# DLRM tower: double-buffered Gram and output row, a streamed pair of id buffers, a deeper one-hot ring, and one broadcast scratch write per subgroup

A Trainium2 kernel in raw Bass, reviewed for correctness before it was run.

## The reference

~~~python
import numpy as np
import jax
import jax.numpy as jnp
def _softmax(x, axis=-1):
    return jax.nn.softmax(x, axis=axis)
def _gelu(x):
    return jax.nn.gelu(x, approximate=True)
def _silu(x):
    return jax.nn.silu(x)
def _sigmoid(x):
    return jax.nn.sigmoid(x)
def _layernorm(x, axis=-1, eps=1e-05):
    m = jnp.mean(x, axis=axis, keepdims=True)
    v = jnp.var(x, axis=axis, keepdims=True)
    return (x - m) / jnp.sqrt(v + eps)
def _scatter_add(tgt, idx, src, axis=0):
    return tgt.at[idx].add(src)
def _segment_sum(src, seg, n):
    return jax.ops.segment_sum(src, seg, n)
kernel_name = 'mk_dlrm_tower_d1_rec_r8_3bea3f'
def setup_inputs(seed: int=0):
    np.random.seed(seed)
    _w = jnp.asarray
    def _rec_inputs():
        import jax
        import jax.numpy as jnp
        _tk = jax.random.key(seed)
        ids = jnp.stack([jax.random.randint(jax.random.fold_in(_tk, 200 + f), (2048,), 0, v, jnp.int32) for f, v in enumerate([12500, 125000, 1250, 12500, 12500, 12500, 1250, 12500, 1250, 12500, 1000, 1250, 12500, 1250, 1000, 1250, 12500, 1000, 1000, 1000, 1000, 1250, 1250, 1250, 1000, 1000])], axis=1)
        tbl_0 = 0.05 * jax.random.normal(jax.random.fold_in(_tk, 500 + 0), (12500, 128), jnp.float32)
        tbl_1 = 0.05 * jax.random.normal(jax.random.fold_in(_tk, 500 + 1), (125000, 128), jnp.float32)
        tbl_2 = 0.05 * jax.random.normal(jax.random.fold_in(_tk, 500 + 2), (1250, 128), jnp.float32)
        tbl_3 = 0.05 * jax.random.normal(jax.random.fold_in(_tk, 500 + 3), (12500, 128), jnp.float32)
        tbl_4 = 0.05 * jax.random.normal(jax.random.fold_in(_tk, 500 + 4), (12500, 128), jnp.float32)
        tbl_5 = 0.05 * jax.random.normal(jax.random.fold_in(_tk, 500 + 5), (12500, 128), jnp.float32)
        tbl_6 = 0.05 * jax.random.normal(jax.random.fold_in(_tk, 500 + 6), (1250, 128), jnp.float32)
        tbl_7 = 0.05 * jax.random.normal(jax.random.fold_in(_tk, 500 + 7), (12500, 128), jnp.float32)
        tbl_8 = 0.05 * jax.random.normal(jax.random.fold_in(_tk, 500 + 8), (1250, 128), jnp.float32)
        tbl_9 = 0.05 * jax.random.normal(jax.random.fold_in(_tk, 500 + 9), (12500, 128), jnp.float32)
        tbl_10 = 0.05 * jax.random.normal(jax.random.fold_in(_tk, 500 + 10), (1000, 128), jnp.float32)
        tbl_11 = 0.05 * jax.random.normal(jax.random.fold_in(_tk, 500 + 11), (1250, 128), jnp.float32)
        tbl_12 = 0.05 * jax.random.normal(jax.random.fold_in(_tk, 500 + 12), (12500, 128), jnp.float32)
        tbl_13 = 0.05 * jax.random.normal(jax.random.fold_in(_tk, 500 + 13), (1250, 128), jnp.float32)
        tbl_14 = 0.05 * jax.random.normal(jax.random.fold_in(_tk, 500 + 14), (1000, 128), jnp.float32)
        tbl_15 = 0.05 * jax.random.normal(jax.random.fold_in(_tk, 500 + 15), (1250, 128), jnp.float32)
        tbl_16 = 0.05 * jax.random.normal(jax.random.fold_in(_tk, 500 + 16), (12500, 128), jnp.float32)
        tbl_17 = 0.05 * jax.random.normal(jax.random.fold_in(_tk, 500 + 17), (1000, 128), jnp.float32)
        tbl_18 = 0.05 * jax.random.normal(jax.random.fold_in(_tk, 500 + 18), (1000, 128), jnp.float32)
        tbl_19 = 0.05 * jax.random.normal(jax.random.fold_in(_tk, 500 + 19), (1000, 128), jnp.float32)
        tbl_20 = 0.05 * jax.random.normal(jax.random.fold_in(_tk, 500 + 20), (1000, 128), jnp.float32)
        tbl_21 = 0.05 * jax.random.normal(jax.random.fold_in(_tk, 500 + 21), (1250, 128), jnp.float32)
        tbl_22 = 0.05 * jax.random.normal(jax.random.fold_in(_tk, 500 + 22), (1250, 128), jnp.float32)
        tbl_23 = 0.05 * jax.random.normal(jax.random.fold_in(_tk, 500 + 23), (1250, 128), jnp.float32)
        tbl_24 = 0.05 * jax.random.normal(jax.random.fold_in(_tk, 500 + 24), (1000, 128), jnp.float32)
        tbl_25 = 0.05 * jax.random.normal(jax.random.fold_in(_tk, 500 + 25), (1000, 128), jnp.float32)
        _rk = jax.random.fold_in(_tk, 7)
        r_dense_features = -0.000520686 + 1.00062 * jax.random.normal(jax.random.fold_in(_rk, 101), (2048, 128), jnp.float32)
        W_top1 = 0.0405887 * jax.random.normal(jax.random.fold_in(_tk, 801), (607, 512), jnp.float32)
        W_top2 = 0.0441942 * jax.random.normal(jax.random.fold_in(_tk, 802), (512, 256), jnp.float32)
        W_top3 = 0.0625 * jax.random.normal(jax.random.fold_in(_tk, 803), (256, 1), jnp.float32)
        b_top1 = jnp.zeros((512,), jnp.float32)
        b_top2 = jnp.zeros((256,), jnp.float32)
        return (r_dense_features, ids, tbl_0, tbl_1, tbl_2, tbl_3, tbl_4, tbl_5, tbl_6, tbl_7, tbl_8, tbl_9, tbl_10, tbl_11, tbl_12, tbl_13, tbl_14, tbl_15, tbl_16, tbl_17, tbl_18, tbl_19, tbl_20, tbl_21, tbl_22, tbl_23, tbl_24, tbl_25, W_top1, b_top1, W_top2, b_top2, W_top3)
    r_dense_features, ids, tbl_0, tbl_1, tbl_2, tbl_3, tbl_4, tbl_5, tbl_6, tbl_7, tbl_8, tbl_9, tbl_10, tbl_11, tbl_12, tbl_13, tbl_14, tbl_15, tbl_16, tbl_17, tbl_18, tbl_19, tbl_20, tbl_21, tbl_22, tbl_23, tbl_24, tbl_25, W_top1, b_top1, W_top2, b_top2, W_top3 = _rec_inputs()
    def _L0_rec_setup():
        import jax, jax.numpy as jnp
        import numpy as np
        F = 26
        B, D = (2048, 128)
        _IU0, _IU1 = np.triu_indices(F + 1, k=1)
        _IU0 = jnp.asarray(_IU0)
        _IU1 = jnp.asarray(_IU1)
        key = jax.random.key(seed)
        k1, k2 = jax.random.split(key)
        dense_features = jax.random.normal(k1, (B, D), dtype=jnp.float32)
        sparse_features = jax.random.normal(k2, (B, F, D), dtype=jnp.float32)
        return {'dense_features': dense_features, 'sparse_features': sparse_features}
    _L0_rec_all = _L0_rec_setup()
    _L0_rec_in = {k: v for k, v in _L0_rec_all.items() if k in ()}
    del _L0_rec_all
    return {'r_dense_features': r_dense_features, 'ids': ids, 'tbl_0': tbl_0, 'tbl_1': tbl_1, 'tbl_2': tbl_2, 'tbl_3': tbl_3, 'tbl_4': tbl_4, 'tbl_5': tbl_5, 'tbl_6': tbl_6, 'tbl_7': tbl_7, 'tbl_8': tbl_8, 'tbl_9': tbl_9, 'tbl_10': tbl_10, 'tbl_11': tbl_11, 'tbl_12': tbl_12, 'tbl_13': tbl_13, 'tbl_14': tbl_14, 'tbl_15': tbl_15, 'tbl_16': tbl_16, 'tbl_17': tbl_17, 'tbl_18': tbl_18, 'tbl_19': tbl_19, 'tbl_20': tbl_20, 'tbl_21': tbl_21, 'tbl_22': tbl_22, 'tbl_23': tbl_23, 'tbl_24': tbl_24, 'tbl_25': tbl_25, 'W_top1': W_top1, 'b_top1': b_top1, 'W_top2': W_top2, 'b_top2': b_top2, 'W_top3': W_top3}
def reference(r_dense_features, ids, tbl_0, tbl_1, tbl_2, tbl_3, tbl_4, tbl_5, tbl_6, tbl_7, tbl_8, tbl_9, tbl_10, tbl_11, tbl_12, tbl_13, tbl_14, tbl_15, tbl_16, tbl_17, tbl_18, tbl_19, tbl_20, tbl_21, tbl_22, tbl_23, tbl_24, tbl_25, W_top1, b_top1, W_top2, b_top2, W_top3):
    import jax
    import jax.numpy as jnp
    def _L0_rec_ref(dense_features, sparse_features):
        import jax, jax.numpy as jnp
        import numpy as np
        F = 26
        B, D = (2048, 128)
        _IU0, _IU1 = np.triu_indices(F + 1, k=1)
        _IU0 = jnp.asarray(_IU0)
        _IU1 = jnp.asarray(_IU1)
        combined = jnp.concatenate([dense_features[:, None, :], sparse_features], axis=1)
        interactions = jnp.einsum('bfd,bgd->bfg', combined, combined)
        interactions_flat = interactions[:, _IU0, _IU1]
        return jnp.concatenate([dense_features, interactions_flat], axis=1)
    e = jnp.stack([tbl_0[ids[:, 0]], tbl_1[ids[:, 1]], tbl_2[ids[:, 2]], tbl_3[ids[:, 3]], tbl_4[ids[:, 4]], tbl_5[ids[:, 5]], tbl_6[ids[:, 6]], tbl_7[ids[:, 7]], tbl_8[ids[:, 8]], tbl_9[ids[:, 9]], tbl_10[ids[:, 10]], tbl_11[ids[:, 11]], tbl_12[ids[:, 12]], tbl_13[ids[:, 13]], tbl_14[ids[:, 14]], tbl_15[ids[:, 15]], tbl_16[ids[:, 16]], tbl_17[ids[:, 17]], tbl_18[ids[:, 18]], tbl_19[ids[:, 19]], tbl_20[ids[:, 20]], tbl_21[ids[:, 21]], tbl_22[ids[:, 22]], tbl_23[ids[:, 23]], tbl_24[ids[:, 24]], tbl_25[ids[:, 25]]], axis=1)
    z = _L0_rec_ref(r_dense_features, e)
    z = z.reshape(z.shape[0], -1)
    h = jnp.concatenate([z, r_dense_features], axis=1)
    h = jnp.maximum(h @ W_top1 + b_top1, 0.0)
    h = jnp.maximum(h @ W_top2 + b_top2, 0.0)
    y = h @ W_top3
    return y
_drawn_inputs = setup_inputs
def setup_inputs(seed=0):
    import zlib
    import numpy as np
    out = dict(_drawn_inputs(seed))
    spreads = {'b_top1': (0.0, 0.1), 'b_top2': (0.0, 0.1)}
    factors = {}
    for name, (base, spread) in spreads.items():
        noise = np.random.default_rng([zlib.crc32(name.encode()), seed]).standard_normal(out[name].shape)
        drawn = base * np.exp(spread * noise) if base else spread * noise
        out[name] = jnp.asarray(drawn.astype(out[name].dtype))
    for name, factor in factors.items():
        out[name] = (out[name] * factor).astype(out[name].dtype)
    return out
~~~

## The kernel before

This version passed the check below.

~~~python
import numpy as np
import concourse.bass as bass
import concourse.mybir as mybir
from contextlib import ExitStack
FP32 = mybir.dt.float32
FP32R = mybir.dt.float32r
INT32 = mybir.dt.int32
UINT32 = mybir.dt.uint32
ALU = mybir.AluOpType
ACT = mybir.ActivationFunctionType
BATCH, D = 2048, 128
TABLE_ROWS = [12500, 125000, 1250, 12500, 12500, 12500, 1250, 12500, 1250, 12500, 1000, 1250, 12500,
              1250, 1000, 1250, 12500, 1000, 1000, 1000, 1000, 1250, 1250, 1250, 1000, 1000]
N_TABLES = len(TABLE_ROWS)
HID1, HID2 = 512, 256
ONEHOT_ROWS = 1000
ONEHOT = [f for f in range(N_TABLES) if TABLE_ROWS[f] == ONEHOT_ROWS][:7]
GATHERED = [f for f in range(N_TABLES) if f not in ONEHOT]
NO, NG = len(ONEHOT), len(GATHERED)
F = 1 + N_TABLES
ORDER = [0] + [1 + f for f in GATHERED] + [1 + f for f in ONEHOT]
TILE = 128
TILES = BATCH // TILE
SC = 4
SUPERS = TILES // SC
SCB = SC * TILE
S4 = 4
GRP = TILE // S4
KROWS = 125
KT = ONEHOT_ROWS // KROWS
HALF = F // 2
JEXT = F + HALF
PI = 9
NP3 = F // PI
PAIRS = PI * HALF
TRF = 4
NTR = -(-NG // TRF)
Q_L1, Q_L2, Q_L3 = 3, 5, 7
GPB = 4
NGR = GRP // GPB
RING = 4
BATCH_OH = RING // 2
BATCHES = KT // BATCH_OH
def dlrm_tower(nc, dense_t, idx_rows, ids_onehot, tables, w_dense, w_pairs, b1, w2, b2, w3, out):
    ctx = ExitStack()
    with ctx:
        def sb(name, shape, dt=FP32):
            return ctx.enter_context(nc.sbuf_tensor(name, shape, dt))
        def ps(name, shape):
            return ctx.enter_context(nc.psum_tensor(name, shape, FP32))
        def sem(name):
            return ctx.enter_context(nc.semaphore(name))
        rows = sb("rows", [128, SC, NG, D])
        idx_all = sb("idx_all", [128, TILES * NG], INT32)
        idx = sb("idx", [128, SC, NG], INT32)
        feat = sb("feat", [128, 2, GRP, S4, F])
        picked = sb("picked", [128, NO, SCB])
        tab_hi = sb("tab_hi", [KROWS, NO, KT, D], FP32R)
        tab_lo = sb("tab_lo", [KROWS, NO, KT, D], FP32R)
        ids_bc = sb("ids_bc", [KROWS, NO, SCB], INT32)
        onehot = sb("onehot", [KROWS, RING, SCB], FP32R)
        row_int = sb("row_int", [KROWS, KT], INT32)
        row_no = sb("row_no", [KROWS, KT])
        gram = sb("gram", [S4 * F, S4 * F, GRP])
        pairs = sb("pairs", [PAIRS, 2, NP3, TILE])
        dense = sb("dense", [128, BATCH])
        wd = feat[:, 1].rearrange("p g s f -> p (g s f)")[:, 0:2 * HID1].rearrange("p (h n) -> p h n", h=2)
        wds = sb("wds", [128, HID1])
        wp = sb("wp", [PAIRS, NP3, HID1])
        w2s = sb("w2s", [128, HID1 // 128, HID2])
        w3s = sb("w3s", [128, HID2 // 128])
        b1s = sb("b1s", [128, HID1 // 128])
        b2s = sb("b2s", [128, HID2 // 128])
        h1 = sb("h1", [128, HID1 // 128, TILE])
        h2 = sb("h2", [128, HID2 // 128, TILE])
        y = sb("y", [1, BATCH])
        ident = sb("ident", [128, 128])
        scratch = [nc.dram_tensor(f"gram_scratch{p}", [S4, (F + 1) * JEXT * GRP], FP32, kind="Internal").ap()
                   for p in range(2)]
        ps_tr = ps("ps_tr", [128, 2, 512])
        ps_gr = ps("ps_gr", [128, 2, 512])
        ps_oh = ps("ps_oh", [128, 2, 512])
        ps_l1 = ps("ps_l1", [128, 512])
        ps_l2 = ps("ps_l2", [128, 512])
        idx_in = sem("idx_in")
        tile_begun = sem("tile_begun")
        idx_set = sem("idx_set")
        rows_in = [sem(f"rows_in{t}") for t in range(SC)]
        tab_in = [sem(f"tab_in{n}") for n in range(4)]
        tab_h = sem("tab_h")
        tab_l = sem("tab_l")
        ids_in = sem("ids_in")
        w_in = sem("w_in")
        dense_in = sem("dense_in")
        rowno_i = sem("rowno_i")
        rowno_f = sem("rowno_f")
        ident0 = sem("ident0")
        ident1 = sem("ident1")
        wds_ok = sem("wds_ok")
        oh_set = sem("oh_set")
        oh_used = sem("oh_used")
        pick_sb = sem("pick_sb")
        tr_ps = sem("tr_ps")
        tr_sb = [sem("tr_sb_act"), sem("tr_sb_dve")]
        side = sem("side")
        gr_ps = sem("gr_ps")
        gr_sb = [sem("gr_sb_act"), sem("gr_sb_dve")]
        scr_in = sem("scr_in")
        pairs_in = [sem("pairs_in0"), sem("pairs_in1")]
        l1_ps = sem("l1_ps")
        l1_sb = sem("l1_sb")
        l2_ps = sem("l2_ps")
        l2_sb = sem("l2_sb")
        l3_ps = sem("l3_ps")
        y_sb = sem("y_sb")
        y_out = sem("y_out")
        W_IN = 16 * 6
        SCRW = 16 * 2 * S4
        PRW = 16 * NP3 * S4
        def fills(par, n):
            return (n + 1 - par) // 2
        def tr_copy(t, j):
            n = min(TRF, NG - TRF * j)
            f0 = 1 + TRF * j
            return (feat[:, t % 2, :, :, f0:f0 + n].rearrange("d g s f -> d f s g"),
                    ps_tr[:, (NTR * t + j) % 2, 0:n * TILE].rearrange("d (f s g) -> d f s g", f=n, s=S4))
        def gr_copy(q):
            return (gram[:, :, GPB * q:GPB * q + GPB],
                    ps_gr[0:S4 * F, q % 2, 0:GPB * S4 * F].rearrange("p (g c) -> p c g", g=GPB))
        block = ctx.enter_context(nc.Block())
        @block.sync
        def _(sp):
            def load_ids(k):
                sp.dma_start(ids_bc[:], ids_onehot[:, bass.ds(k * SCB, SCB)].unsqueeze(0)
                             .to_broadcast([KROWS, NO, SCB])).then_inc(ids_in, 16)
            sp.dma_start(idx_all[:], idx_rows).then_inc(idx_in, 16)
            load_ids(0)
            for n in range(NO):
                if n >= 4:
                    sp.wait_ge(tab_l, n - 3)
                sp.dma_start(rows[0:KROWS, 2 + n % 2, 8 * (n // 2 % 2):8 * (n // 2 % 2) + 8, :],
                             tables[ONEHOT[n]].rearrange("(p k) d -> p k d", k=KT)).then_inc(tab_in[n % 4], 16)
            sp.dma_start(dense[:], dense_t).then_inc(dense_in, 16)
            def superchunk(k, first, last):
                for t in range(SC):
                    tile = SC * k + t
                    n_gram = sp.compute_val(NGR // 2 * (tile + 1))
                    n_back = sp.compute_val(PRW * (2 * k + t // 2))
                    n_scratch = sp.compute_val(SCRW * (tile + 1))
                    n_layer1 = None if first and t < 2 else sp.compute_val(tile - 1)
                    if t == SC - 1 and not last:
                        sp.wait_ge(oh_set, BATCHES * NO * (k + 1))
                        load_ids(k + 1)
                    sp.wait_ge(gr_sb[0], n_gram)
                    sp.wait_ge(gr_sb[1], n_gram)
                    if not (first and t < 2):
                        sp.wait_ge(l1_ps, n_layer1)
                        sp.wait_ge(pairs_in[t % 2], n_back)
                    for s in range(S4):
                        block_s = gram[F * s:F * s + F, F * s:F * s + F, :]
                        to = scratch[t % 2][s, 0:F * JEXT * GRP].rearrange("(i j g) -> i j g", i=F, j=JEXT)
                        sp.dma_start(to[:, 0:F, :], block_s).then_inc(scr_in, 16)
                        sp.dma_start(to[F - HALF:F, F:JEXT, :],
                                     gram[F * s + F - HALF:F * s + F, F * s:F * s + HALF, :]).then_inc(scr_in, 16)
                    sp.wait_ge(scr_in, n_scratch)
                    for a in range(NP3):
                        for s in range(S4):
                            at = (a * PI * (JEXT + 1) + 1) * GRP
                            skew = scratch[t % 2][s, at:at + PI * (JEXT + 1) * GRP].rearrange(
                                "(i k g) -> i k g", i=PI, k=JEXT + 1)[:, 0:HALF, :]
                            sp.dma_start(pairs[:, t % 2, a, GRP * s:GRP * s + GRP], skew).then_inc(pairs_in[t % 2], 16)
            superchunk(0, True, False)
            with sp.Fori(1, SUPERS - 1) as k:
                superchunk(k, False, False)
            superchunk(SUPERS - 1, False, True)
            sp.wait_ge(y_sb, TILES)
            sp.dma_start(out.rearrange("b o -> o b"), y[:]).then_inc(y_out, 16)
            sp.wait_ge(y_out, 16)
        @block.gpsimd
        def _(pool):
            def superchunk(k, first):
                for t in range(SC):
                    tile = SC * k + t
                    if not first:
                        pool.wait_ge(tr_ps, NTR * (tile - SC + 1))
                    nc.gpsimd.tensor_copy(idx[:, t, :], idx_all[:, bass.ds(tile * NG, NG)]).then_inc(idx_set, 1)
                    pool.wait_ge(idx_set, tile + 1)
                    pool.sem_inc(tile_begun, 1)
                    if first and t == 2:
                        pool.wait_ge(tab_l, NO)
                    for n, f in enumerate(GATHERED):
                        pool.indirect_dma_start(
                            out=rows[:, t, n, :], out_offset=None, in_=tables[f],
                            in_offset=bass.IndirectOffsetOnAxis(ap=idx[:, t, n:n + 1].bitcast(UINT32), axis=0),
                        ).then_inc(rows_in[t], 16)
            nc.gpsimd.iota(row_int[:], pattern=[[1, KT]], base=0, channel_multiplier=KT).then_inc(rowno_i, 1)
            nc.gpsimd.memset(ident[:], 0.0).then_inc(ident0, 1)
            pool.wait_ge(ident0, 1)
            nc.gpsimd.affine_select(out=ident[:], in_=ident[:], compare_op=ALU.not_equal, fill=1.0, base=0,
                                    pattern=[[-1, 128]], channel_multiplier=1).then_inc(ident1, 1)
            pool.wait_ge(idx_in, 16)
            superchunk(0, True)
            with pool.Fori(1, SUPERS) as k:
                superchunk(k, False)
        @block.scalar
        def _(act):
            for n in range(NO):
                act.wait_ge(tab_in[n % 4], 16 * (n // 4 + 1))
                act.copy(tab_hi[:, n], rows[0:KROWS, 2 + n % 2, 8 * (n // 2 % 2):8 * (n // 2 % 2) + 8, :]).then_inc(tab_h, 1)
            act.dma_start(wd, w_dense.rearrange("(h p) n -> p h n", h=2)).then_inc(w_in, 16)
            act.dma_start(wp[:], w_pairs.rearrange("(a p) n -> p a n", a=NP3)).then_inc(w_in, 16)
            act.dma_start(w2s[:], w2.rearrange("(c p) n -> p c n", p=128)).then_inc(w_in, 16)
            with nc.allow_non_contiguous_dma(reason="a few columns"):
                act.dma_start(w3s[:], w3.rearrange("(c p) o -> p (c o)", p=128)).then_inc(w_in, 16)
                act.dma_start(b1s[:], b1.rearrange("(c p) -> p c", p=128)).then_inc(w_in, 16)
                act.dma_start(b2s[:], b2.rearrange("(c p) -> p c", p=128)).then_inc(w_in, 16)
            act.wait_ge(w_in, W_IN)
            def pick_out(k, first, n):
                act.wait_ge(oh_used, BATCHES * (NO * k + n + 1))
                if n == 0 and not first:
                    act.wait_ge(side, 2 * SC * k)
                act.copy(picked[:, n, :], ps_oh[:, n % 2, :]).then_inc(pick_sb, 1)
            def transposed(k, first, t, j):
                if (NTR * t + j) % 2 == 0:
                    if j < 2 and not (first and t < 2):
                        act.wait_ge(gr_ps, NGR * (SC * k + t - 1))
                    act.wait_ge(tr_ps, NTR * (SC * k + t) + j + 1)
                    act.copy(*tr_copy(t, j)).then_inc(tr_sb[0], 1)
            def relu1(tile):
                for c in range(HID1 // 128):
                    if c == 0:
                        act.wait_ge(l1_ps, tile + 1)
                    act.activation(h1[:, c, :], ps_l1[:, c * TILE:(c + 1) * TILE], ACT.Relu,
                                   bias=b1s[:, c:c + 1]).then_inc(l1_sb, 1)
            def superchunk(k, first):
                for n in range(NO):
                    pick_out(k, first, n)
                    if not first and n >= NO - NTR:
                        transposed(k, first, 0, n - (NO - NTR))
                if first:
                    for j in range(NTR):
                        transposed(k, first, 0, j)
                    act.wait_ge(wds_ok, 1)
                for t in range(SC):
                    tile = SC * k + t
                    for q in range(NGR):
                        if q % 2 == 0:
                            if q == 0 and not (first and t == 0):
                                act.wait_ge(scr_in, SCRW * tile)
                            act.wait_ge(gr_ps, NGR * tile + q + 1)
                            act.copy(*gr_copy(q)).then_inc(gr_sb[0], 1)
                        if t < SC - 1 and q < NTR:
                            transposed(k, first, t + 1, q)
                        if q == Q_L1 and not (first and t < 2):
                            relu1(tile - 2)
            superchunk(0, True)
            with act.Fori(1, SUPERS) as k:
                superchunk(k, False)
            relu1(TILES - 2)
            relu1(TILES - 1)
        @block.vector
        def _(dve):
            dve.wait_ge(rowno_i, 1)
            nc.vector.tensor_copy(row_no[:], row_int[:]).then_inc(rowno_f, 1)
            dve.wait_ge(rowno_f, 1)
            def split_table(n):
                dve.wait_ge(tab_h, n + 1)
                nc.vector.tensor_tensor(tab_lo[:, n], rows[0:KROWS, 2 + n % 2, 8 * (n // 2 % 2):8 * (n // 2 % 2) + 8, :],
                                        tab_hi[:, n].bitcast(FP32), ALU.subtract).then_inc(tab_l, 1)
            def make_onehots(k, first, n):
                for h in range(BATCHES):
                    m = n * BATCHES + h
                    if not (first and m < 2):
                        dve.wait_ge(oh_used, NO * BATCHES * k + m - 1)
                    for i in range(BATCH_OH):
                        kt = h * BATCH_OH + i
                        last = nc.vector.tensor_scalar(onehot[:, kt % RING, :], ids_bc[:, n, :],
                                                       row_no[:, kt:kt + 1], None, ALU.is_equal)
                    last.then_inc(oh_set, 1)
            def relu2(tile):
                for c in range(HID2 // 128):
                    if c == 0:
                        dve.wait_ge(l2_ps, tile + 1)
                    nc.vector.tensor_scalar(h2[:, c, :], ps_l2[:, c * TILE:(c + 1) * TILE], b2s[:, c:c + 1], 0.0,
                                            ALU.add, ALU.max).then_inc(l2_sb, 1)
            def take_y(tile):
                dve.wait_ge(l3_ps, tile + 1)
                nc.vector.tensor_copy(y[:, bass.ds(tile * TILE, TILE)],
                                      ps_l2[0:1, HID2:HID2 + TILE]).then_inc(y_sb, 1)
            def side_features(k, first, t):
                if not (first and t < 2):
                    dve.wait_ge(gr_ps, NGR * (SC * k + t - 1))
                nc.vector.tensor_copy(feat[:, t % 2, :, :, 0].rearrange("d g s -> d s g"),
                                      dense[:, bass.ds((SC * k + t) * TILE, TILE)].rearrange("d (s g) -> d s g", s=S4)
                                      ).then_inc(side, 1)
                if t == 0:
                    dve.wait_ge(pick_sb, NO * (k + 1))
                nc.vector.tensor_copy(feat[:, t % 2, :, :, 1 + NG:F].rearrange("d g s f -> d f s g"),
                                      picked[:, :, t * TILE:(t + 1) * TILE].rearrange("d f (s g) -> d f s g", s=S4)
                                      ).then_inc(side, 1)
            def transposed(k, first, t, j):
                if (NTR * t + j) % 2 == 1:
                    if j < 2 and not (first and t < 2):
                        dve.wait_ge(gr_ps, NGR * (SC * k + t - 1))
                    dve.wait_ge(tr_ps, NTR * (SC * k + t) + j + 1)
                    nc.vector.tensor_copy(*tr_copy(t, j)).then_inc(tr_sb[1], 1)
            def superchunk(k, first):
                dve.wait_ge(ids_in, 16 * (k + 1))
                for n in range(NO):
                    if first:
                        split_table(n)
                    make_onehots(k, first, n)
                    if not first and n >= NO - NTR:
                        transposed(k, first, 0, n - (NO - NTR))
                if first:
                    dve.wait_ge(w_in, W_IN)
                    nc.vector.tensor_tensor(wds[:], wd[:, 0], wd[:, 1], ALU.add).then_inc(wds_ok, 1)
                    for j in range(NTR):
                        transposed(k, first, 0, j)
                    dve.wait_ge(dense_in, 16)
                side_features(k, first, 0)
                for t in range(SC):
                    tile = SC * k + t
                    if t < SC - 1:
                        side_features(k, first, t + 1)
                    for q in range(NGR):
                        if q % 2 == 1:
                            if q == 1 and not (first and t == 0):
                                dve.wait_ge(scr_in, SCRW * tile)
                            dve.wait_ge(gr_ps, NGR * tile + q + 1)
                            nc.vector.tensor_copy(*gr_copy(q)).then_inc(gr_sb[1], 1)
                        if t < SC - 1 and q < NTR:
                            transposed(k, first, t + 1, q)
                        if q == Q_L2 and not (first and t < 2):
                            relu2(tile - 2)
                    if not (first and t < 2):
                        take_y(tile - 2)
            superchunk(0, True)
            with dve.Fori(1, SUPERS) as k:
                superchunk(k, False)
            for tile in range(TILES - 2, TILES):
                relu2(tile)
                take_y(tile)
        @block.tensor
        def _(pe):
            def pick(k, first, n):
                if n >= 2:
                    pe.wait_ge(pick_sb, NO * k + n - 1)
                elif not first:
                    pe.wait_ge(pick_sb, NO * k)
                if first:
                    pe.wait_ge(tab_l, n + 1)
                for h in range(BATCHES):
                    pe.wait_ge(oh_set, BATCHES * (NO * k + n) + h + 1)
                    for i in range(BATCH_OH):
                        kt = h * BATCH_OH + i
                        pe.matmul(ps_oh[:, n % 2, :], tab_hi[:, n, kt, :], onehot[:, kt % RING, :],
                                  start=(kt == 0), stop=False)
                        last = pe.matmul(ps_oh[:, n % 2, :], tab_lo[:, n, kt, :], onehot[:, kt % RING, :],
                                         start=False, stop=(kt == KT - 1))
                    last.then_inc(oh_used, 1)
            def transposes(k, first, t, j):
                if j == 0:
                    pe.wait_ge(rows_in[t], 16 * NG * (k + 1))
                n = NTR * t + j
                if not (first and n < 2):
                    pe.wait_ge(tr_sb[n % 2], (NTR * SC // 2) * k + fills(n % 2, n))
                for i in range(min(TRF, NG - TRF * j)):
                    last = pe.transpose(ps_tr[:, n % 2, i * TILE:(i + 1) * TILE], rows[:, t, TRF * j + i, :], ident[:])
                last.then_inc(tr_ps, 1)
            def interactions(k, first, t, q):
                tile = SC * k + t
                if q == 0:
                    done = NTR * (t + 1)
                    pe.wait_ge(tr_sb[0], (NTR * SC // 2) * k + fills(0, done))
                    pe.wait_ge(tr_sb[1], (NTR * SC // 2) * k + fills(1, done))
                    pe.wait_ge(side, 2 * (tile + 1))
                if not (first and t == 0 and q < 2):
                    pe.wait_ge(gr_sb[q % 2], NGR // 2 * tile + q // 2)
                for i in range(GPB):
                    four = feat[:, t % 2, q * GPB + i].rearrange("d s f -> d (s f)")
                    last = pe.matmul(ps_gr[0:S4 * F, q % 2, i * S4 * F:(i + 1) * S4 * F], four, four,
                                     start=True, stop=True)
                last.then_inc(gr_ps, 1)
            def layer1(tile, par, n_par):
                pe.wait_ge(pairs_in[par], PRW * n_par)
                for c in range(HID1 // 128):
                    cols = slice(c * 128, (c + 1) * 128)
                    to = ps_l1[:, cols]
                    pe.matmul(to, wds[:, cols], dense[:, bass.ds(tile * TILE, TILE)], start=True, stop=False)
                    for a in range(NP3):
                        last = pe.matmul(to, wp[:, a, cols], pairs[:, par, a, :], start=False, stop=(a == NP3 - 1))
                last.then_inc(l1_ps, 1)
            def layer2(tile):
                pe.wait_ge(l1_sb, HID1 // 128 * (tile + 1))
                for m in range(HID2 // 128):
                    for c in range(HID1 // 128):
                        last = pe.matmul(ps_l2[:, m * TILE:(m + 1) * TILE], w2s[:, c, m * 128:(m + 1) * 128], h1[:, c, :],
                                         start=(c == 0), stop=(c == HID1 // 128 - 1))
                last.then_inc(l2_ps, 1)
            def layer3(tile):
                pe.wait_ge(l2_sb, HID2 // 128 * (tile + 1))
                for m in range(HID2 // 128):
                    last = pe.matmul(ps_l2[0:1, HID2:HID2 + TILE], w3s[:, m:m + 1], h2[:, m, :],
                                     start=(m == 0), stop=(m == HID2 // 128 - 1))
                last.then_inc(l3_ps, 1)
            def superchunk(k, first):
                for n in range(NO):
                    pick(k, first, n)
                    if not first and n >= NO - NTR:
                        transposes(k, first, 0, n - (NO - NTR))
                if first:
                    for j in range(NTR):
                        transposes(k, first, 0, j)
                for t in range(SC):
                    tile = SC * k + t
                    mlp = not (first and t < 2)
                    for q in range(NGR):
                        interactions(k, first, t, q)
                        if t < SC - 1 and q < NTR:
                            transposes(k, first, t + 1, q)
                        if mlp and q == Q_L1:
                            if first and t == 2:
                                pe.wait_ge(w_in, W_IN)
                                pe.wait_ge(wds_ok, 1)
                            else:
                                pe.wait_ge(l1_sb, HID1 // 128 * (tile - 2))
                            layer1(tile - 2, t % 2, 2 * k + t // 2)
                        if mlp and q == Q_L2:
                            if not (first and t == 2):
                                pe.wait_ge(y_sb, tile - 2)
                            layer2(tile - 2)
                        if mlp and q == Q_L3:
                            layer3(tile - 2)
            pe.wait_ge(ident1, 1)
            superchunk(0, True)
            with pe.Fori(1, SUPERS) as k:
                superchunk(k, False)
            for tile in range(TILES - 2, TILES):
                pe.wait_ge(l1_sb, HID1 // 128 * tile)
                layer1(tile, tile % 2, tile // 2 + 1)
                pe.wait_ge(y_sb, tile)
                layer2(tile)
                layer3(tile)
def kernel(**inputs):
    import concourse.bacc as bacc
    from concourse.bass_utils import run_bass_kernel_spmd
    a = {n: np.asarray(v) for n, v in inputs.items()}
    pair_row = np.zeros((F, F), np.int64)
    i0, i1 = np.triu_indices(F, k=1)
    pair_row[i0, i1] = D + np.arange(len(i0))
    order = []
    for i in range(F):
        for k in range(1, HALF + 1):
            i_ref, j_ref = ORDER[i], ORDER[(i + k) % F]
            order.append(pair_row[min(i_ref, j_ref), max(i_ref, j_ref)])
    w1 = a["W_top1"]
    n_pairs = len(order)
    arrays = {
        "dense_t": a["r_dense_features"].T,
        "idx_rows": a["ids"][:, GATHERED].reshape(TILES, TILE, NG).transpose(1, 0, 2).reshape(TILE, TILES * NG),
        "ids_onehot": a["ids"][:, ONEHOT].T,
        "w_dense": np.concatenate([w1[:D], w1[D + n_pairs:]]),
        "w_pairs": w1[np.array(order)],
        "b1": a["b_top1"], "w2": a["W_top2"], "b2": a["b_top2"], "w3": a["W_top3"],
    }
    arrays.update({f"tbl_{f}": a[f"tbl_{f}"] for f in range(N_TABLES)})
    arrays = {n: np.ascontiguousarray(v) for n, v in arrays.items()}
    nc = bacc.Bacc("TRN2", target_bir_lowering=False, num_devices=1)
    ap = {n: nc.dram_tensor(n, v.shape, mybir.dt.from_np(v.dtype), kind="ExternalInput").ap() for n, v in arrays.items()}
    out = nc.dram_tensor("y_out", (BATCH, 1), FP32, kind="ExternalOutput").ap()
    dlrm_tower(nc, ap["dense_t"], ap["idx_rows"], ap["ids_onehot"], [ap[f"tbl_{f}"] for f in range(N_TABLES)],
               ap["w_dense"], ap["w_pairs"], ap["b1"], ap["w2"], ap["b2"], ap["w3"], out)
    r = run_bass_kernel_spmd(nc, [arrays], core_ids=[0])
    return r.results[0]["y_out"]
~~~

## The change

The change loosens the coupling between engines in the DLRM tower. The Gram buffer gets two slots by tile parity, its cyclic extension is written by one broadcast DMA per subgroup into rows of width `2 * F`, and the one-hot ring holds three batches. To pay for this in SBUF, the broadcast ids shrink from all seven tables to two slots refilled by the Scalar queue, and `y` becomes two tile-sized slots stored as they are finished. Weight loads are also issued earlier, after four of the seven table conversions.

~~~diff
--- before.py
+++ after.py
@@ -28,19 +28,19 @@
 GRP = TILE // S4
 KROWS = 125
 KT = ONEHOT_ROWS // KROWS
 HALF = F // 2
-JEXT = F + HALF
+JEXT = 2 * F
 PI = 9
 NP3 = F // PI
 PAIRS = PI * HALF
 TRF = 4
 NTR = -(-NG // TRF)
 Q_L1, Q_L2, Q_L3 = 3, 5, 7
 GPB = 4
 NGR = GRP // GPB
-RING = 4
-BATCH_OH = RING // 2
+BATCH_OH = 2
+RING = 3
 BATCHES = KT // BATCH_OH
 def dlrm_tower(nc, dense_t, idx_rows, ids_onehot, tables, w_dense, w_pairs, b1, w2, b2, w3, out):
     ctx = ExitStack()
     with ctx:
@@ -56,13 +56,13 @@
         feat = sb("feat", [128, 2, GRP, S4, F])
         picked = sb("picked", [128, NO, SCB])
         tab_hi = sb("tab_hi", [KROWS, NO, KT, D], FP32R)
         tab_lo = sb("tab_lo", [KROWS, NO, KT, D], FP32R)
-        ids_bc = sb("ids_bc", [KROWS, NO, SCB], INT32)
-        onehot = sb("onehot", [KROWS, RING, SCB], FP32R)
+        ids_bc = sb("ids_bc", [KROWS, 2, SCB], INT32)
+        onehot = sb("onehot", [KROWS, RING * BATCH_OH, SCB], FP32R)
         row_int = sb("row_int", [KROWS, KT], INT32)
         row_no = sb("row_no", [KROWS, KT])
-        gram = sb("gram", [S4 * F, S4 * F, GRP])
+        gram = sb("gram", [S4 * F, 2, S4 * F, GRP])
         pairs = sb("pairs", [PAIRS, 2, NP3, TILE])
         dense = sb("dense", [128, BATCH])
         wd = feat[:, 1].rearrange("p g s f -> p (g s f)")[:, 0:2 * HID1].rearrange("p (h n) -> p h n", h=2)
         wds = sb("wds", [128, HID1])
@@ -72,9 +72,9 @@
         b1s = sb("b1s", [128, HID1 // 128])
         b2s = sb("b2s", [128, HID2 // 128])
         h1 = sb("h1", [128, HID1 // 128, TILE])
         h2 = sb("h2", [128, HID2 // 128, TILE])
-        y = sb("y", [1, BATCH])
+        y = sb("y", [1, 2, TILE])
         ident = sb("ident", [128, 128])
         scratch = [nc.dram_tensor(f"gram_scratch{p}", [S4, (F + 1) * JEXT * GRP], FP32, kind="Internal").ap()
                    for p in range(2)]
         ps_tr = ps("ps_tr", [128, 2, 512])
@@ -88,9 +88,9 @@
         rows_in = [sem(f"rows_in{t}") for t in range(SC)]
         tab_in = [sem(f"tab_in{n}") for n in range(4)]
         tab_h = sem("tab_h")
         tab_l = sem("tab_l")
-        ids_in = sem("ids_in")
+        ids_in = [sem("ids_in0"), sem("ids_in1")]
         w_in = sem("w_in")
         dense_in = sem("dense_in")
         rowno_i = sem("rowno_i")
         rowno_f = sem("rowno_f")
@@ -114,69 +114,65 @@
         l3_ps = sem("l3_ps")
         y_sb = sem("y_sb")
         y_out = sem("y_out")
         W_IN = 16 * 6
-        SCRW = 16 * 2 * S4
+        SCRW = 16 * S4
         PRW = 16 * NP3 * S4
         def fills(par, n):
             return (n + 1 - par) // 2
         def tr_copy(t, j):
             n = min(TRF, NG - TRF * j)
             f0 = 1 + TRF * j
             return (feat[:, t % 2, :, :, f0:f0 + n].rearrange("d g s f -> d f s g"),
                     ps_tr[:, (NTR * t + j) % 2, 0:n * TILE].rearrange("d (f s g) -> d f s g", f=n, s=S4))
-        def gr_copy(q):
-            return (gram[:, :, GPB * q:GPB * q + GPB],
+        def gr_copy(t, q):
+            return (gram[:, t % 2, :, GPB * q:GPB * q + GPB],
                     ps_gr[0:S4 * F, q % 2, 0:GPB * S4 * F].rearrange("p (g c) -> p c g", g=GPB))
         block = ctx.enter_context(nc.Block())
         @block.sync
         def _(sp):
-            def load_ids(k):
-                sp.dma_start(ids_bc[:], ids_onehot[:, bass.ds(k * SCB, SCB)].unsqueeze(0)
-                             .to_broadcast([KROWS, NO, SCB])).then_inc(ids_in, 16)
             sp.dma_start(idx_all[:], idx_rows).then_inc(idx_in, 16)
-            load_ids(0)
             for n in range(NO):
                 if n >= 4:
                     sp.wait_ge(tab_l, n - 3)
                 sp.dma_start(rows[0:KROWS, 2 + n % 2, 8 * (n // 2 % 2):8 * (n // 2 % 2) + 8, :],
                              tables[ONEHOT[n]].rearrange("(p k) d -> p k d", k=KT)).then_inc(tab_in[n % 4], 16)
             sp.dma_start(dense[:], dense_t).then_inc(dense_in, 16)
-            def superchunk(k, first, last):
+            def store_y(tile, par):
+                sp.dma_start(out[bass.ds(tile * TILE, TILE), :].rearrange("b o -> o b"), y[:, par, :]).then_inc(y_out, 16)
+            def superchunk(k, first):
                 for t in range(SC):
                     tile = SC * k + t
                     n_gram = sp.compute_val(NGR // 2 * (tile + 1))
                     n_back = sp.compute_val(PRW * (2 * k + t // 2))
                     n_scratch = sp.compute_val(SCRW * (tile + 1))
                     n_layer1 = None if first and t < 2 else sp.compute_val(tile - 1)
-                    if t == SC - 1 and not last:
-                        sp.wait_ge(oh_set, BATCHES * NO * (k + 1))
-                        load_ids(k + 1)
                     sp.wait_ge(gr_sb[0], n_gram)
                     sp.wait_ge(gr_sb[1], n_gram)
                     if not (first and t < 2):
                         sp.wait_ge(l1_ps, n_layer1)
                         sp.wait_ge(pairs_in[t % 2], n_back)
                     for s in range(S4):
-                        block_s = gram[F * s:F * s + F, F * s:F * s + F, :]
-                        to = scratch[t % 2][s, 0:F * JEXT * GRP].rearrange("(i j g) -> i j g", i=F, j=JEXT)
-                        sp.dma_start(to[:, 0:F, :], block_s).then_inc(scr_in, 16)
-                        sp.dma_start(to[F - HALF:F, F:JEXT, :],
-                                     gram[F * s + F - HALF:F * s + F, F * s:F * s + HALF, :]).then_inc(scr_in, 16)
+                        block_s = gram[F * s:F * s + F, t % 2, F * s:F * s + F, :].rearrange("i j g -> i (j g)")
+                        to = scratch[t % 2][s, 0:F * JEXT * GRP].rearrange("(i r c) -> i r c", i=F, r=2)
+                        sp.dma_start(to, block_s.unsqueeze(1).to_broadcast([F, 2, F * GRP])).then_inc(scr_in, 16)
                     sp.wait_ge(scr_in, n_scratch)
                     for a in range(NP3):
                         for s in range(S4):
                             at = (a * PI * (JEXT + 1) + 1) * GRP
                             skew = scratch[t % 2][s, at:at + PI * (JEXT + 1) * GRP].rearrange(
                                 "(i k g) -> i k g", i=PI, k=JEXT + 1)[:, 0:HALF, :]
                             sp.dma_start(pairs[:, t % 2, a, GRP * s:GRP * s + GRP], skew).then_inc(pairs_in[t % 2], 16)
-            superchunk(0, True, False)
-            with sp.Fori(1, SUPERS - 1) as k:
-                superchunk(k, False, False)
-            superchunk(SUPERS - 1, False, True)
-            sp.wait_ge(y_sb, TILES)
-            sp.dma_start(out.rearrange("b o -> o b"), y[:]).then_inc(y_out, 16)
-            sp.wait_ge(y_out, 16)
+                    if not (first and t < 2):
+                        sp.wait_ge(y_sb, n_layer1)
+                        store_y(tile - 2, t % 2)
+            superchunk(0, True)
+            with sp.Fori(1, SUPERS) as k:
+                superchunk(k, False)
+            for tile in range(TILES - 2, TILES):
+                sp.wait_ge(y_sb, tile + 1)
+                store_y(tile, tile % 2)
+            sp.wait_ge(y_out, 16 * TILES)
         @block.gpsimd
         def _(pool):
             def superchunk(k, first):
                 for t in range(SC):
@@ -203,19 +199,16 @@
             with pool.Fori(1, SUPERS) as k:
                 superchunk(k, False)
         @block.scalar
         def _(act):
-            for n in range(NO):
+            def load_ids(k, n):
+                act.dma_start(ids_bc[:, n % 2, :], ids_onehot[n, bass.ds(k * SCB, SCB)].unsqueeze(0)
+                              .to_broadcast([KROWS, SCB])).then_inc(ids_in[n % 2], 16)
+            load_ids(0, 0)
+            load_ids(0, 1)
+            def high_part(n):
                 act.wait_ge(tab_in[n % 4], 16 * (n // 4 + 1))
                 act.copy(tab_hi[:, n], rows[0:KROWS, 2 + n % 2, 8 * (n // 2 % 2):8 * (n // 2 % 2) + 8, :]).then_inc(tab_h, 1)
-            act.dma_start(wd, w_dense.rearrange("(h p) n -> p h n", h=2)).then_inc(w_in, 16)
-            act.dma_start(wp[:], w_pairs.rearrange("(a p) n -> p a n", a=NP3)).then_inc(w_in, 16)
-            act.dma_start(w2s[:], w2.rearrange("(c p) n -> p c n", p=128)).then_inc(w_in, 16)
-            with nc.allow_non_contiguous_dma(reason="a few columns"):
-                act.dma_start(w3s[:], w3.rearrange("(c p) o -> p (c o)", p=128)).then_inc(w_in, 16)
-                act.dma_start(b1s[:], b1.rearrange("(c p) -> p c", p=128)).then_inc(w_in, 16)
-                act.dma_start(b2s[:], b2.rearrange("(c p) -> p c", p=128)).then_inc(w_in, 16)
-            act.wait_ge(w_in, W_IN)
             def pick_out(k, first, n):
                 act.wait_ge(oh_used, BATCHES * (NO * k + n + 1))
                 if n == 0 and not first:
                     act.wait_ge(side, 2 * SC * k)
@@ -231,32 +224,51 @@
                     if c == 0:
                         act.wait_ge(l1_ps, tile + 1)
                     act.activation(h1[:, c, :], ps_l1[:, c * TILE:(c + 1) * TILE], ACT.Relu,
                                    bias=b1s[:, c:c + 1]).then_inc(l1_sb, 1)
-            def superchunk(k, first):
+            def superchunk(k, first, last):
                 for n in range(NO):
+                    if n + 2 < NO or not last:
+                        act.wait_ge(oh_set, BATCHES * (NO * k + n + 1))
+                        if n + 2 < NO:
+                            load_ids(k, n + 2)
+                        else:
+                            load_ids(k + 1, n + 2 - NO)
                     pick_out(k, first, n)
+                    if first and n + 4 < NO:
+                        high_part(n + 4)
                     if not first and n >= NO - NTR:
                         transposed(k, first, 0, n - (NO - NTR))
                 if first:
                     for j in range(NTR):
                         transposed(k, first, 0, j)
+                    act.wait_ge(w_in, W_IN)
                     act.wait_ge(wds_ok, 1)
                 for t in range(SC):
                     tile = SC * k + t
                     for q in range(NGR):
                         if q % 2 == 0:
-                            if q == 0 and not (first and t == 0):
-                                act.wait_ge(scr_in, SCRW * tile)
+                            if q == 0 and not (first and t < 2):
+                                act.wait_ge(scr_in, SCRW * (tile - 1))
                             act.wait_ge(gr_ps, NGR * tile + q + 1)
-                            act.copy(*gr_copy(q)).then_inc(gr_sb[0], 1)
+                            act.copy(*gr_copy(t, q)).then_inc(gr_sb[0], 1)
                         if t < SC - 1 and q < NTR:
                             transposed(k, first, t + 1, q)
                         if q == Q_L1 and not (first and t < 2):
                             relu1(tile - 2)
-            superchunk(0, True)
-            with act.Fori(1, SUPERS) as k:
-                superchunk(k, False)
+            for n in range(4):
+                high_part(n)
+            act.dma_start(wd, w_dense.rearrange("(h p) n -> p h n", h=2)).then_inc(w_in, 16)
+            act.dma_start(wp[:], w_pairs.rearrange("(a p) n -> p a n", a=NP3)).then_inc(w_in, 16)
+            act.dma_start(w2s[:], w2.rearrange("(c p) n -> p c n", p=128)).then_inc(w_in, 16)
+            with nc.allow_non_contiguous_dma(reason="a few columns"):
+                act.dma_start(w3s[:], w3.rearrange("(c p) o -> p (c o)", p=128)).then_inc(w_in, 16)
+                act.dma_start(b1s[:], b1.rearrange("(c p) -> p c", p=128)).then_inc(w_in, 16)
+                act.dma_start(b2s[:], b2.rearrange("(c p) -> p c", p=128)).then_inc(w_in, 16)
+            superchunk(0, True, False)
+            with act.Fori(1, SUPERS - 1) as k:
+                superchunk(k, False, False)
+            superchunk(SUPERS - 1, False, True)
             relu1(TILES - 2)
             relu1(TILES - 1)
         @block.vector
         def _(dve):
@@ -267,27 +279,29 @@
                 dve.wait_ge(tab_h, n + 1)
                 nc.vector.tensor_tensor(tab_lo[:, n], rows[0:KROWS, 2 + n % 2, 8 * (n // 2 % 2):8 * (n // 2 % 2) + 8, :],
                                         tab_hi[:, n].bitcast(FP32), ALU.subtract).then_inc(tab_l, 1)
             def make_onehots(k, first, n):
+                dve.wait_ge(ids_in[n % 2], 16 * ((NO + 1 - n % 2) // 2 * k + n // 2 + 1))
                 for h in range(BATCHES):
                     m = n * BATCHES + h
-                    if not (first and m < 2):
-                        dve.wait_ge(oh_used, NO * BATCHES * k + m - 1)
+                    if m >= RING:
+                        dve.wait_ge(oh_used, NO * BATCHES * k + m + 1 - RING)
+                    elif not first:
+                        dve.wait_ge(oh_used, NO * BATCHES * k)
                     for i in range(BATCH_OH):
                         kt = h * BATCH_OH + i
-                        last = nc.vector.tensor_scalar(onehot[:, kt % RING, :], ids_bc[:, n, :],
+                        last = nc.vector.tensor_scalar(onehot[:, m % RING * BATCH_OH + i, :], ids_bc[:, n % 2, :],
                                                        row_no[:, kt:kt + 1], None, ALU.is_equal)
                     last.then_inc(oh_set, 1)
             def relu2(tile):
                 for c in range(HID2 // 128):
                     if c == 0:
                         dve.wait_ge(l2_ps, tile + 1)
                     nc.vector.tensor_scalar(h2[:, c, :], ps_l2[:, c * TILE:(c + 1) * TILE], b2s[:, c:c + 1], 0.0,
                                             ALU.add, ALU.max).then_inc(l2_sb, 1)
-            def take_y(tile):
+            def take_y(tile, par):
                 dve.wait_ge(l3_ps, tile + 1)
-                nc.vector.tensor_copy(y[:, bass.ds(tile * TILE, TILE)],
-                                      ps_l2[0:1, HID2:HID2 + TILE]).then_inc(y_sb, 1)
+                nc.vector.tensor_copy(y[:, par, :], ps_l2[0:1, HID2:HID2 + TILE]).then_inc(y_sb, 1)
             def side_features(k, first, t):
                 if not (first and t < 2):
                     dve.wait_ge(gr_ps, NGR * (SC * k + t - 1))
                 nc.vector.tensor_copy(feat[:, t % 2, :, :, 0].rearrange("d g s -> d s g"),
@@ -304,9 +318,8 @@
                         dve.wait_ge(gr_ps, NGR * (SC * k + t - 1))
                     dve.wait_ge(tr_ps, NTR * (SC * k + t) + j + 1)
                     nc.vector.tensor_copy(*tr_copy(t, j)).then_inc(tr_sb[1], 1)
             def superchunk(k, first):
-                dve.wait_ge(ids_in, 16 * (k + 1))
                 for n in range(NO):
                     if first:
                         split_table(n)
                     make_onehots(k, first, n)
@@ -324,24 +337,27 @@
                     if t < SC - 1:
                         side_features(k, first, t + 1)
                     for q in range(NGR):
                         if q % 2 == 1:
-                            if q == 1 and not (first and t == 0):
-                                dve.wait_ge(scr_in, SCRW * tile)
+                            if q == 1 and not (first and t < 2):
+                                dve.wait_ge(scr_in, SCRW * (tile - 1))
                             dve.wait_ge(gr_ps, NGR * tile + q + 1)
-                            nc.vector.tensor_copy(*gr_copy(q)).then_inc(gr_sb[1], 1)
+                            nc.vector.tensor_copy(*gr_copy(t, q)).then_inc(gr_sb[1], 1)
                         if t < SC - 1 and q < NTR:
                             transposed(k, first, t + 1, q)
                         if q == Q_L2 and not (first and t < 2):
                             relu2(tile - 2)
                     if not (first and t < 2):
-                        take_y(tile - 2)
+                        if not (first and t == 2 or first and t == 3):
+                            dve.wait_ge(y_out, 16 * (tile - 3))
+                        take_y(tile - 2, t % 2)
             superchunk(0, True)
             with dve.Fori(1, SUPERS) as k:
                 superchunk(k, False)
             for tile in range(TILES - 2, TILES):
                 relu2(tile)
-                take_y(tile)
+                dve.wait_ge(y_out, 16 * (tile - 1))
+                take_y(tile, tile % 2)
         @block.tensor
         def _(pe):
             def pick(k, first, n):
                 if n >= 2:
@@ -352,12 +368,12 @@
                     pe.wait_ge(tab_l, n + 1)
                 for h in range(BATCHES):
                     pe.wait_ge(oh_set, BATCHES * (NO * k + n) + h + 1)
                     for i in range(BATCH_OH):
-                        kt = h * BATCH_OH + i
-                        pe.matmul(ps_oh[:, n % 2, :], tab_hi[:, n, kt, :], onehot[:, kt % RING, :],
+                        kt, m = h * BATCH_OH + i, n * BATCHES + h
+                        pe.matmul(ps_oh[:, n % 2, :], tab_hi[:, n, kt, :], onehot[:, m % RING * BATCH_OH + i, :],
                                   start=(kt == 0), stop=False)
-                        last = pe.matmul(ps_oh[:, n % 2, :], tab_lo[:, n, kt, :], onehot[:, kt % RING, :],
+                        last = pe.matmul(ps_oh[:, n % 2, :], tab_lo[:, n, kt, :], onehot[:, m % RING * BATCH_OH + i, :],
                                          start=False, stop=(kt == KT - 1))
                     last.then_inc(oh_used, 1)
             def transposes(k, first, t, j):
                 if j == 0:
~~~

## The check

The check is the build for the chip, then a run in the instruction-level simulator with its race detector on. The run must end, and the outputs must be finite and agree with the reference within bounds. The ways it can end:

A. it passes
B. a data race: two accesses to the same memory (SBUF, PSUM or DRAM) that nothing orders, a PSUM bank conflict among them
C. a semaphore race: a wait that different increments can meet, or an increment or clear that is not ordered with a wait and can change what the wait sees
D. deadlock or hang: instructions wait on each other for ever, whether the build finds the cycle, the simulator stops, or the run times out
E. NaN or inf turns up in an output or on the way
F. wrong values: finite, but they differ from the reference by more than the check allows
G. a read of memory that was never written or still holds another tile's data, or an access out of bounds
H. the build refuses the kernel: no space, an operand or instruction that the hardware rules do not allow, or a check of the builder such as low-precision accumulation
I. the chip stops the program with an error

## The review, before the run

**Space.** The SBUF tensors now add up to about 212,048 bytes per partition, against 211,536 before. The Trainium skill page on SBUF leaves about 208 KiB (212,992) after the descriptor scratch. It is tight, but it fits. PSUM still uses eight banks.

**Scratch layout.** A row is now the 27 Gram columns twice, so `JEXT` = 54. The skew reads row I, columns I+1 to I+13. The largest column is 39, all of it written. The furthest end of the slice is 1486 of 1512 groups. The stride-0 repeat is on the source, and each destination element is named once. `SCRW = 16 * S4` matches four DMAs per tile. Safe.

**Gram slots.** Tile `tile` overwrites the slot of `tile - 2` after `scr_in >= SCRW * (tile - 1)`. SP waits for each tile's full count before issuing the next tile's writes, so that value has one meaning. Safe.

**One-hot ring.** Batch m waits for m-2 used batches, so slot m % 3 is free. At a new superchunk it waits for all 28. PE uses the same `m % RING * BATCH_OH + i`. Safe.

**Table split and weights.** `high_part(n + 4)` follows `pick_out(n)` for n = 0..2. The DVE's `tab_h` waits for tables 4 to 6 are met in that order, with no cycle. `wd` lies in `feat[:, 1]`, which is written only after `wds_ok`. Safe.

**ids_bc, the least trusted place.** The slot is `n % 2` and NO = 7 is odd, so the sequence is 0,1,0,1,0,1,0 and then 0,1 again. Tables (k,6) and (k+1,0) are neighbours in slot 0.

The Scalar loop refills two tables ahead after `act.wait_ge(oh_set, BATCHES * (NO * k + n + 1))`. For n = 0..4 the refill goes to the slot just finished. At n = 5 it calls `load_ids(k + 1, n + 2 - NO)`, which is `load_ids(k + 1, 0)`, into slot 0.

At k = 0 the wait there is `oh_set >= 24`, so the DVE has finished table 5, which sits in slot 1. Slot 0 holds table 6, loaded at n = 4 and not yet consumed. The DVE will read it in eight `tensor_scalar` ops from `ids_bc[:, n % 2, :]`.

Nothing orders those reads before the new DMA write; that would need `oh_set >= 28`. The DMA starts as soon as table 5 is done, while the DVE is still in `split_table(6)` and the one-hots of table 6. The two really do overlap in time. The load of (k,6) is also not known to be finished when the load of (k+1,0) is issued.

The counts do not help. `16 * ((NO + 1 - n % 2) // 2 * k + n // 2 + 1)` correctly gives four loads on slot 0 and three on slot 1 per superchunk. But both neighbouring loads increment `ids_in[0]`, so `ids_in[0] >= 64` could be met partly by the wrong one. That is a secondary semaphore fault. The n = 6 refill, into slot 1 after table 6, is fine.

**y slots.** `take_y(tile - 2)` waits `y_out >= 16 * (tile - 3)`, the right total. However, one semaphore serves two slots. SP may issue the store of `tile - 3` before that of `tile - 4` is known complete, so the increments are ambiguous. The Trainium skill page on DMA asks for one semaphore per in-flight slot. This arises only from tile 4 onward, after the id collision of the first superchunk.

**Deadlock.** `take_y` depends on a store two tiles back, and SP's `y_sb` wait depends only on the current tile's DVE work. The Scalar waits on `oh_set` need PE to have consumed batches that depend only on earlier picks. No cycle found.

**Which comes first.** The DMA touches `ids_bc` slot 0 before it increments `ids_in[0]`. The unordered write against the DVE reads, or against the previous load, should therefore be reported before any semaphore complaint.

A 3%, B 66%, C 22%, D 1%, E 0%, F 4%, G 1%, H 3%, I 0%

Forecast: B

## The result

The version failed with a data race.

~~~text
RaceCondition: Single-core race (core 0)
WRITE(ids_bc) without proper synchronization with prior op READ(ids_bc) which is DVE instruction #58, but this WRITE is only synchronized with DVE instructions through #55. The current op is SDMA packets on HWDGE queue of Activation (qActDynamicHW) engines 0,1,2,3,4 (#13 on engine 0).
Prior Instruction I-1455 : DVE TensorScalarPtr out=[dt.float32r@onehot_set+512:[[3072, 125], [1, 512]]] in=[dt.int32@ids_bc_set:[[1024, 125], [1, 512]], dt.float32@row_no_set+1:[[8, 125], [1, 1]]] op0=AluOpType.is_equal reverse0=False op1=AluOpType.bypass reverse1=False apply_transpose=False is_tensor_scalar_addr=False is_scalar_tensor_tensor=False is_tensor_tensor_scan=False negate_second_output=False  update:S[oh_set]++1
Current Instruction I-900 : ACT DMACopy wait:S[oh_set]>=24 out=[dt.int32@ids_bc_set:[[1024, 125], [1, 512]]] in=[dt.int32@ids_onehot_set+512:[[0, 125], [1, 512]]] queue=qActDynamicHW mode=Copy oob_is_err=True cce_op=AluOpType.bypass single_packet=False ant_dge_precooked=True  update:S[ids_in0]+=16
~~~

## The repair

A later version passed the same check. Against the failing version:

~~~diff
--- before.py
+++ after.py
@@ -113,7 +113,7 @@
         l2_sb = sem("l2_sb")
         l3_ps = sem("l3_ps")
         y_sb = sem("y_sb")
-        y_out = sem("y_out")
+        y_out = [sem("y_out0"), sem("y_out1")]
         W_IN = 16 * 6
         SCRW = 16 * S4
         PRW = 16 * NP3 * S4
@@ -138,7 +138,7 @@
                              tables[ONEHOT[n]].rearrange("(p k) d -> p k d", k=KT)).then_inc(tab_in[n % 4], 16)
             sp.dma_start(dense[:], dense_t).then_inc(dense_in, 16)
             def store_y(tile, par):
-                sp.dma_start(out[bass.ds(tile * TILE, TILE), :].rearrange("b o -> o b"), y[:, par, :]).then_inc(y_out, 16)
+                sp.dma_start(out[bass.ds(tile * TILE, TILE), :].rearrange("b o -> o b"), y[:, par, :]).then_inc(y_out[par], 16)
             def superchunk(k, first):
                 for t in range(SC):
                     tile = SC * k + t
@@ -171,7 +171,8 @@
             for tile in range(TILES - 2, TILES):
                 sp.wait_ge(y_sb, tile + 1)
                 store_y(tile, tile % 2)
-            sp.wait_ge(y_out, 16 * TILES)
+            for par in range(2):
+                sp.wait_ge(y_out[par], 16 * TILES // 2)
         @block.gpsimd
         def _(pool):
             def superchunk(k, first):
@@ -232,7 +233,7 @@
                         if n + 2 < NO:
                             load_ids(k, n + 2)
                         else:
-                            load_ids(k + 1, n + 2 - NO)
+                            load_ids(k + 1, n % 2)
                     pick_out(k, first, n)
                     if first and n + 4 < NO:
                         high_part(n + 4)
@@ -347,15 +348,15 @@
                         if q == Q_L2 and not (first and t < 2):
                             relu2(tile - 2)
                     if not (first and t < 2):
-                        if not (first and t == 2 or first and t == 3):
-                            dve.wait_ge(y_out, 16 * (tile - 3))
+                        if not first:
+                            dve.wait_ge(y_out[t % 2], 16 * (2 * k + t // 2 - 1))
                         take_y(tile - 2, t % 2)
             superchunk(0, True)
             with dve.Fori(1, SUPERS) as k:
                 superchunk(k, False)
             for tile in range(TILES - 2, TILES):
                 relu2(tile)
-                dve.wait_ge(y_out, 16 * (tile - 1))
+                dve.wait_ge(y_out[tile % 2], 16 * (tile // 2))
                 take_y(tile, tile % 2)
         @block.tensor
         def _(pe):
~~~

## Which parts matter

Each of these was run through the same check:

- only the part of the repair at lines 235 to 235 (from `load_ids(k + 1, n + 2 - NO)`) of the failing version: failed with a semaphore race ("SemaphoreRace: DVE (I-1807) waits for semaphore $141 y_out >= 16, which can be met by SP (I-124) (incremented it to 16) and also by SP (I-147) (incremented it to 32): on hardware the wait may pass after either.")
- the repair without its part at lines 235 to 235 (from `load_ids(k + 1, n + 2 - NO)`) of the failing version: failed with a data race, as before

## Why

The fault is the refill order in the Scalar loop. `ids_bc` has two slots chosen by `n % 2`, and `NO` is 7. Tables 0 to 6 of one superchunk use slots 0,1,0,1,0,1,0, and table 0 of the next uses slot 0 again. Looking two tables ahead therefore keeps the slot's parity only inside a superchunk. At `n = 5` the code calls `load_ids(k + 1, n + 2 - NO)`, which is `load_ids(k + 1, 0)`. That writes slot 0, although the wait before it vouches for tables up to 5 and no further, and table 5 lies in slot 1. Slot 0 still belongs to table 6, loaded at `n = 4`.

The tool's message fits this count.

- The write waits for `S[oh_set]>=24`, which is `BATCHES * (NO * k + n + 1)` = 4 × 6 at k = 0, n = 5.
- Its source is `ids_onehot_set+512`: row 0, column `SCB`, so table 0 of superchunk 1. It updates `ids_in0`.
- The DVE issues one `row_no` copy, then one split and eight one-hots per table. Counted from 1, table 5 ends at #55, the split of table 6 is #56, and its one-hots start at #57.
- So #58 is `kt = 1` of table 6. Its operands agree: `row_no_set+1`, and one-hot slot 1, because m = 24 gives `m % RING` = 0 with i = 1.

"Only synchronized with DVE instructions through #55" is exactly what `oh_set >= 24` proves. The reads for table 6 are left unordered against the write. They would need 28.

The repair at line 235 is `load_ids(k + 1, n % 2)`. At `n = 5` it now loads table 1 into slot 1, which table 5 has just left. At `n = 6`, after `oh_set >= 28`, it loads table 0 into slot 0, which table 6 has just left. Every refill then goes to the slot whose last reader the preceding wait covers. Slot 0 still gets four loads per superchunk and slot 1 three, in the order the `ids_in` waits expect. This is a cure, because the write is really ordered after the reads.

The `y_out` lines do not touch this race. The repair without line 235 failed with the data race as before. They remove a second, independent fault that the first one hid: with line 235 alone the run failed with a semaphore race on `y_out >= 16`.

That wait is `16 * (tile - 3)` at tile 4. It means the store of tile 0, but SP issues the store of tile 1 without having waited on `y_out` for the first. Both raise the same semaphore.

With `y_out[par]`, each store of one parity is issued only after the DVE has waited for the previous store of that parity. The new count, `16 * (2 * k + t // 2 - 1)`, is 16 for each store of that parity up to `tile - 4`. At k = 1, t = 0 it is 16. The tail waits for 112 on each semaphore, seven stores, and SP ends at 128, eight stores. The change to `if not first` selects the same tiles as the old condition.

The evidence does not settle whether the DMA landed before the later reads of table 6 in the simulated run, nor what values would have come out. It also does not show whether the mixed increments on `ids_in[0]` in the failing version would have been reported by themselves.

## On a chip

Yes, it could: nothing in the code holds the DMA back until table 6 has been read, so if its bytes land before the last read of table 6, those one-hots are built from the next superchunk's table 0 ids and the scores come out finite but wrong. The second fault can also do harm, since the Trainium skill's page on DMA says a wait on a semaphore shared by two DMAs in flight can pass before the earlier one has landed, which here would let `y` be overwritten before its store is done. The first rests on the code and the tool message, the second on that page; no chip run is shown.

## The review in hindsight

The review found the cause and chose the right letter. The deciding step was writing out the slot sequence for an odd `NO`, "0,1,0,1,0,1,0 and then 0,1 again", and then asking at `n = 5` which table the wait of 24 covers and which one slot 0 still holds. The tool printed the same wait, the same target semaphore and a read of table 6.

It also named the fault behind the first one: one `y_out` for two slots, "only from tile 4 onward". The run with line 235 alone confirmed it, with a wait on `y_out >= 16`. Ranking the data race ahead of that was right.

One statement went further than the code allows: "The DMA starts as soon as table 5 is done" and "The two really do overlap in time". The DMA also needs the Scalar engine to have reached that wait, after `pick_out(4)`. The code shows a missing order; the timing was not worked out.

## What to carry to other kernels

When a buffer is cut to a few slots and refilled ahead, write out the slot sequence across the loop boundary, above all when the number of users per trip is not a multiple of the slot count. For each refill, compare the slot being written with the slot whose last reader the preceding wait covers. Give each slot with a DMA in flight its own semaphore, and after repairing one race look for the next, because the check stops at the first.
